# A change to a kernel

A Trainium2 kernel in raw Bass. Each change is traced through the code before it is run; then its result is given, and at the end why.

## The inputs

From the reference program:

~~~python
kernel_name = 'mk_macaron_d1_jaxref_r8_f735e7'
_drawn_inputs = setup_inputs
def setup_inputs(seed: int=0):
    np.random.seed(seed)
    _w = jnp.asarray
    def _L0_attn_setup():
        import jax, jax.numpy as jnp
        import numpy as np
        D_MODEL = 128
        N_HEADS = 16
        D_HEAD = D_MODEL // N_HEADS
        EPS = 1e-06
        B, N = (1, 256)
        def _phi(x):
            return jax.nn.elu(x) + 1.0
        def _split_heads(y, b, n):
            return y.reshape(b, n, N_HEADS, D_HEAD).transpose(0, 2, 1, 3)
        key = jax.random.key(seed)
        ks = jax.random.split(key, 10)
        s = 1.0 / np.sqrt(D_MODEL)
        return {'x': jax.random.normal(ks[0], (B, N, D_MODEL), dtype=jnp.float32), 'mask': jnp.tril(jnp.ones((N, N), dtype=bool)), 'Wq': jax.random.normal(ks[1], (D_MODEL, D_MODEL), dtype=jnp.float32) * s, 'bq': jax.random.normal(ks[2], (D_MODEL,), dtype=jnp.float32) * s, 'Wk': jax.random.normal(ks[3], (D_MODEL, D_MODEL), dtype=jnp.float32) * s, 'bk': jax.random.normal(ks[4], (D_MODEL,), dtype=jnp.float32) * s, 'Wv': jax.random.normal(ks[5], (D_MODEL, D_MODEL), dtype=jnp.float32) * s, 'bv': jax.random.normal(ks[6], (D_MODEL,), dtype=jnp.float32) * s, 'Wo': jax.random.normal(ks[7], (D_MODEL, D_MODEL), dtype=jnp.float32) * s, 'bo': jax.random.normal(ks[8], (D_MODEL,), dtype=jnp.float32) * s}
    _L0_attn_in = _L0_attn_setup()
    def _L0_ffn_setup():
        import jax, jax.numpy as jnp
        import numpy as np
        NUM_EXPERTS = 8
        TOP_K = 2
        B, S, D, DF = (4, 256, 128, 512)
        key = jax.random.key(seed)
        ks = jax.random.split(key, 5)
        scale_in = 1.0 / np.sqrt(D)
        scale_ff = 1.0 / np.sqrt(DF)
        return {'x': jax.random.normal(ks[0], (B, S, D), dtype=jnp.float32), 'Wg': jax.random.normal(ks[1], (D, NUM_EXPERTS), dtype=jnp.float32) * scale_in, 'W1': jax.random.normal(ks[2], (NUM_EXPERTS, D, DF), dtype=jnp.float32) * scale_in, 'b1': jnp.zeros((NUM_EXPERTS, DF), dtype=jnp.float32), 'W2': jax.random.normal(ks[3], (NUM_EXPERTS, DF, D), dtype=jnp.float32) * scale_ff, 'b2': jnp.zeros((NUM_EXPERTS, D), dtype=jnp.float32)}
    _L0_ffn_in = _L0_ffn_setup()
    _d = {'L0_attn_x': _L0_attn_in['x'], 'L0_attn_mask': _L0_attn_in['mask'], 'L0_attn_Wq': _L0_attn_in['Wq'], 'L0_attn_bq': _L0_attn_in['bq'], 'L0_attn_Wk': _L0_attn_in['Wk'], 'L0_attn_bk': _L0_attn_in['bk'], 'L0_attn_Wv': _L0_attn_in['Wv'], 'L0_attn_bv': _L0_attn_in['bv'], 'L0_attn_Wo': _L0_attn_in['Wo'], 'L0_attn_bo': _L0_attn_in['bo'], 'L0_ffn_Wg': _L0_ffn_in['Wg'], 'L0_ffn_W1': _L0_ffn_in['W1'], 'L0_ffn_b1': _L0_ffn_in['b1'], 'L0_ffn_W2': _L0_ffn_in['W2'], 'L0_ffn_b2': _L0_ffn_in['b2']}
    _x0 = _d['L0_attn_x']
    _d['L0_attn_x'] = jax.random.normal(jax.random.fold_in(jax.random.key(seed), 1), (1, 2048, 128), dtype=_x0.dtype)
    del _x0
    return _d
def setup_inputs(seed=0):
    import zlib
    import numpy as np
    out = dict(_drawn_inputs(seed))
    spreads = {'L0_ffn_b1': (0.0, 0.1), 'L0_ffn_b2': (0.0, 0.1)}
    factors = {'L0_attn_bq': 22.089, 'L0_attn_bk': 26.072, 'L0_attn_Wq': 3.116}
    for name, (base, spread) in spreads.items():
        noise = np.random.default_rng([zlib.crc32(name.encode()), seed]).standard_normal(out[name].shape)
        drawn = base * np.exp(spread * noise) if base else spread * noise
        out[name] = jnp.asarray(drawn.astype(out[name].dtype))
    for name, factor in factors.items():
        out[name] = (out[name] * factor).astype(out[name].dtype)
    return out
~~~

## The kernel

This version passes the check below. Parts that the changes do not touch are left out, as marked.

~~~python
from contextlib import ExitStack
import concourse.bass as bass
from concourse import mybir
F32 = mybir.dt.float32
F32R = mybir.dt.float32r
BF16 = mybir.dt.bfloat16
I32 = mybir.dt.int32
U32 = mybir.dt.uint32
ALU = mybir.AluOpType
ACT = mybir.ActivationFunctionType
AX = mybir.AxisListType
P = 128
RING = 3
def at_least(eng, sem, value):
    if isinstance(value, int) and value <= 0:
        return
    eng.wait_ge(sem, value)
def macaron_kernel(nc, x_d, Wa, ba, Wg, W1b, W2, b2, out_d):
    T, D = x_d.shape[1], x_d.shape[2]
    E, DF = W2.shape[0], W2.shape[1]
    H, DH = 16, D // 16
    NT = T // P
    FC = DF // P
    TOPK = 2
    NS = (TOPK * T + E * (P - 1)) // P
    QD = 3 * D
# ... lines 27 to 33 stand in the diff
    ACT_HOTS = ((18, 25), (25, 32))
    FIRST = T
    assert D == P and NS % RING == 0 and T & (T - 1) == 0
    with ExitStack() as ctx:
        def sb(name, shape, dt=F32):
            return ctx.enter_context(nc.sbuf_tensor(name, shape, dt))
        def sem(name):
            return ctx.enter_context(nc.semaphore(name))
        banks = ctx.enter_context(nc.psum_tensor("banks", [P, 8, 512], F32))
        ident = sb("ident", [P, P])
# ... lines 44 to 49 left out
        before = sb("before", [P, E, E])
# ... lines 51 to 64 left out
        b2_blk = sb("b2_blk", [P, NT, P])
# ... lines 66 to 74 left out
        stats = sb("stats", [P, NT, 6])
# ... lines 76 to 108 left out
        w_all = sb("w_all", [P, NT, E])
        w_allT = sb("w_allT", [P, P])
# ... lines 111 to 128 left out
        gap_exp = sb("gap_exp", [P, NT])
        gap_den = sb("gap_den", [P, NT])
        half_w = sb("half_w", [P, TOPK, NT])
        xg = sb("xg", [P, RING, P])
        xgT = sb("xgT", [P, RING, P])
        h_pre = sb("h_pre", [P, RING, DF])
# ... lines 135 to 140 stand in the diff
        expo = sb("expo", [P, 2, 2 * P])
        qk = sb("qk", [P, 2, 2 * P])
        vx = sb("vx", [P, 2, VE, H])
        qT = sb("qT", [P, 2, P])
        kv = sb("kv", [P, 2, DH, P])
        state = sb("state", [P, H * VE])
# ... lines 147 to 153 left out
        mT = sb("mT", [P, 2, P])
        xn_rows = [nc.dram_tensor(f"xn_rows{f}", [T, D], F32).ap() for f in range(2)]
        y_rows = [nc.dram_tensor(f"y_rows{f}", [FIRST + TOPK * T + NS * P, D], F32).ap() for f in range(2)]
        x_in = [sem(f"x_in{c}") for c in range(NC)]
        wg_in, w2_in, b2_in, attn_in = map(sem, ("wg_in", "w2_in", "b2_in", "attn_in"))
        w1b_in = [sem(f"w1b_in{r}") for r in range(RING)]
# ... lines 160 to 166 stand in the diff
        dve_step = sem("dve_step")
        var_ready, std_ready, shift_ready = sem("var_ready"), sem("std_ready"), sem("shift_ready")
        xn_ready, xn_stored = sem("xn_ready"), sem("xn_stored")
        xnT_ps, xnT_sb, logits_ps = sem("xnT_ps"), sem("xnT_sb"), sem("logits_ps")
        chosen_ready, counts_ps, before_ps = sem("chosen_ready"), sem("counts_ps"), sem("before_ps")
        stats_ready = sem("stats_ready")
# ... lines 173 to 179 stand in the diff
        gap_ready, gap_exp_ready = sem("gap_ready"), sem("gap_exp_ready")
        gathered = [sem(f"gathered{r}") for r in range(RING)]
        scattered = [sem(f"scattered{r}") for r in range(RING)]
        xg_ps, xg_sb, h_ps, h_biased, h_gelu = map(sem, ("xg_ps", "xg_sb", "h_ps", "h_biased", "h_gelu"))
        y_ps, y_sb = map(sem, ("y_ps", "y_sb"))
        y_loaded = [[sem(f"y_loaded{k}_{c}") for c in range(NC)] for k in range(TOPK)]
        xa_sb, xa_ps, xaT_sb, qkv_ps = map(sem, ("xa_sb", "xa_ps", "xaT_sb", "qkv_ps"))
        neg_sb, exp_sb, v_sb, phi_sb = map(sem, ("neg_sb", "exp_sb", "v_sb", "phi_sb"))
        qT_ps, qT_sb, kv_sb, prefix_ps = map(sem, ("qT_ps", "qT_sb", "kv_sb", "prefix_ps"))
        state_ps, state_sb, raw_sb = map(sem, ("state_ps", "state_sb", "raw_sb"))
        prod_sb, local_sb, nd_sb, den_sb, rden_sb = map(sem, ("prod_sb", "local_sb", "nd_sb", "den_sb", "rden_sb"))
        merged_sb, m_ps, mT_sb, proj_ps, x_attn = map(sem, ("merged_sb", "m_ps", "mT_sb", "proj_ps", "x_attn"))
        x_final, out_stored = sem("x_final"), sem("out_stored")
        spare_ready, own_ready = sem("spare_ready"), sem("own_ready")
        end_ready, past_step = sem("end_ready"), sem("past_step")
        xg_bank = banks[:, 0, 0:P]
        def y_bank(r): return banks[:, 5 + r, 0:P]
# ... lines 197 to 202 stand in the diff
            return banks[:, bank, first:first + NT * E]
        def parts_done(f, k):
            return len(PARTS[0]) * f + k + 1
        before_bank = banks[:, 7, 0:NT * E]
        count_bank = banks[:, 1, 0:E]
        back_bank = banks[:, 0, 0:2 * NS]
        prefix_bank = banks[:, 0:3, 0:VE // 3 * P]
        qkv_bank = banks[:, 4, 0:QD]
        xa_bank, qT_bank, xn_bank = banks[:, 5, 0:P], banks[:, 5, P:2 * P], banks[:, 4, QD:QD + P]
        def xn_tail_bank(t): return banks[:, (1, 2, 4, 5)[t % 4], 0:P]
        inter_bank = banks[:, 3, 0:H * VE]
        proj_bank, m_bank = banks[:, 6, 0:P], banks[:, 6, P:2 * P]
        state_bank = banks[:, 7, 0:H * VE]
        def slots(eng, body):
            for r in range(RING):
                body(r, r)
            with eng.Fori(1, NS // RING - 1) as j:
# ... lines 220 to 225 left out
        def _(sp):
            x_v = x_d[0].rearrange("(t p) d -> p t d", p=P)
            for c in range(NC):
# ... lines 229 to 236 left out
            for f in range(2):
                rows = xn_rows[f].rearrange("(p s) d -> p s d", p=P)
                for c in range(NC):
# ... lines 240 to 253 left out
                for c in range(NC):
                    for k in range(TOPK):
                        sp.dma_start(y_back[:, k, c * CH:(c + 1) * CH, :],
                                     back_rows[k, :, c * CH:(c + 1) * CH, :]).then_inc(y_loaded[k][c], 16)
            out_v = out_d[0].rearrange("(t p) d -> p t d", p=P)
            for c in range(NC):
                sp.wait_ge(x_final, CH * (c + 1))
                sp.dma_start(out_v[:, c * CH:(c + 1) * CH, :], x[:, c * CH:(c + 1) * CH, :]).then_inc(out_stored, 16)
            sp.wait_ge(out_stored, 16 * NC)
        @block.gpsimd
        def _(pool):
            g = nc.gpsimd
            g.memset(ident[:, :], 0.0).then_inc(const_step, 1)
# ... lines 267 to 271 left out
            g.affine_select(out=ident[:, :], in_=ident[:, :], compare_op=ALU.not_equal, fill=1.0, base=0,
# ... lines 273 to 311 left out
            g.tensor_tensor(b2_blk[:, :, :], b2_rep[:, :].unsqueeze(1).to_broadcast([P, NT, P]),
                            tile_mask[:, :].unsqueeze(2).to_broadcast([P, NT, P]), ALU.mult).then_inc(b2_blk_ready, 1)
            def ffn_moves(f):
# ... lines 315 to 318 left out
                for k, n in enumerate((E // 2, E // 4, E // 8)):
                    pool.wait_ge(past_step, (E + 3) * f + E + k)
                    g.tensor_tensor(past[:, 0:n, :], past[:, 0:n, :], past[:, n:2 * n, :], ALU.add).then_inc(past_step, 1)
                pool.wait_ge(past_step, (E + 3) * f + E + 3)
                g.tensor_scalar(expert_i[:, :], past[:, 0, :], float(E - 1), None, ALU.min).then_inc(experts_ready, 1)
                g.tensor_scalar(expert_w[:, :], past[:, 0, :], float(E - 1), float(DF), ALU.min, ALU.mult).then_inc(expert_w_ready, 1)
                pool.wait_ge(xn_stored, 16 * NC * (f + 1))
                pool.wait_ge(table_ready, f + 1)
                lag = 7
                for n in range(NS + lag):
# ... lines 329 to 336 left out
                        pool.wait_ge(dst_ready, f + 1)
                    if i >= 0:
                        pool.wait_ge(y_sb, NS * f + i + 1)
                        g.indirect_dma_start(
                            out=y_rows[f][:, :],
# ... lines 342 to 352 stand in the diff
                pool.wait_ge(v_sb, i + 1)
                at_least(pool, prefix_ps, i - 1)
                k4 = qk[:, r, P:2 * P].rearrange("p (h d) -> p h d", h=H).unsqueeze(1).to_broadcast([P, DH, H, DH])
                v4 = vx[:, r, 0:DH, :].unsqueeze(3).to_broadcast([P, DH, H, DH])
                o4 = kv[:, r, :, :].rearrange("p e (h d) -> p e h d", h=H)
                g.tensor_tensor(o4, k4, v4, ALU.mult).then_inc(kv_sb, 1)
            def ln3_moments(b):
                t = b * CH
                pool.wait_ge(stats_ready, NT + t + CH)
                at_least(pool, ln3_ready, b)
                st = stats[:, t:t + CH, :]
                g.tensor_tensor(halves_3[:, :, :], st[:, :, 1:3], st[:, :, 4:6], ALU.add).then_inc(ln3_step, 1)
                g.tensor_tensor(apart_3[:, :], st[:, :, 1], st[:, :, 4], ALU.subtract).then_inc(ln3_step, 1)
                pool.wait_ge(ln3_step, b * 7 + 2)
                g.tensor_tensor(halves_3[:, :, :], halves_3[:, :, :], halves_scale[:, :, :], ALU.mult).then_inc(ln3_step, 1)
                g.tensor_tensor(apart_quarter_3[:, :], apart_3[:, :], quarter[:, :], ALU.mult).then_inc(ln3_step, 1)
                pool.wait_ge(ln3_step, b * 7 + 4)
                g.tensor_tensor(apart_3[:, :], apart_3[:, :], apart_quarter_3[:, :], ALU.mult).then_inc(ln3_step, 1)
                g.tensor_tensor(var_3[:, :], halves_3[:, :, 1], eps[:, :], ALU.add).then_inc(ln3_step, 1)
                pool.wait_ge(ln3_step, b * 7 + 6)
                g.tensor_tensor(var_3[:, :], var_3[:, :], apart_3[:, :], ALU.add).then_inc(ln3_step, 1)
            def ln3_roots(b):
# ... lines 375 to 378 left out
                g.tensor_tensor(shift_3[:, t:t + CH], halves_3[:, :, 0], rstd_3[:, t:t + CH], ALU.mult).then_inc(ln3_ready, 1)
            def add_bo(j):
                pool.wait_ge(xa_sb, 2 * j + 2)
                x2 = x[:, 2 * j:2 * j + 2, :]
                g.tensor_tensor(x2, x2, w_fold[:, QD:].unsqueeze(1).to_broadcast([P, 2, P]), ALU.add).then_inc(bo_added, 1)
            def own_heads(i):
                pool.wait_ge(raw_sb, i + 1)
                pool.wait_ge(inter_ps, i + 1)
                g.tensor_tensor(state[:, :], state_raw[:, :], head_mask[:, :, :].rearrange("p e h -> p (e h)"),
# ... lines 388 to 395 stand in the diff
                if i > CH and i % CH == 3:
                    ln3_moments(i // CH - 1)
                if i > 2 * CH and i % CH == 1:
                    ln3_roots(i // CH - 2)
                if 0 < i:
                    own_heads(i - 1)
            ln3_roots(NC - 2)
            ln3_moments(NC - 1)
            ln3_roots(NC - 1)
            ffn_moves(1)
        @block.scalar
        def _(act):
            s = nc.scalar
            def ffn(f):
                if f == 0:
                    for half in range(2):
# ... lines 412 to 414 left out
                        for c in range(half * NC // 2, (half + 1) * NC // 2):
                            act.wait_ge(xnT_ps, c + 1)
                            s.copy(xnT[:, c * CH * P:(c + 1) * CH * P], xnT_bank(c)).then_inc(xnT_sb, 1)
                if f == 0:
                    act.wait_ge(fold_ps, 1)
                    s.copy(wg_mid[:, :], banks[:, 1, 0:E]).then_inc(fold_sb, 1)
                    s.copy(w_fold[:, :], banks[:, 7, :]).then_inc(fold_sb, 1)
                act.wait_ge(lo_ready, f + 1)
                for k, (a, b) in enumerate(ACT_HOTS):
                    for q in range(a, b):
                        ins = s.activation(off[:, q, :], lane_no[:, :], ACT.Square, scale=-1.0, bias=lo_f[:, q:q + 1])
                    ins.then_inc(off_ready, 1)
                    act.wait_ge(off_ready, len(ACT_HOTS) * f + k + 1)
                    s.activation(lo_hot[:, a:b, :], off[:, a:b, :], ACT.Relu, scale=-1.0,
# ... lines 429 to 431 left out
                s.activation(gap_exp[:, :], gap[:, :], ACT.Exp).then_inc(gap_exp_ready, 1)
                s.activation(warm[:, f, 1:2], tri[:, 0:1], ACT.Gelu_apprx_tanh)
                base = NS * f
                def rows(i, r):
                    act.wait_ge(xg_ps, base + i + 1)
                    at_least(act, h_ps, base + i - RING + 1)
                    s.copy(xgT[:, r, :], xg_bank).then_inc(xg_sb, 1)
                def step(i, r, lead=True):
                    if lead:
                        rows(i + 2, (r + 2) % RING)
# ... lines 442 to 460 stand in the diff
                s.activation(xn[:, t, :], x[:, t, :], ACT.Identity,
                             bias=shift_3[:, t:t + 1], scale=rstd_3[:, t:t + 1]).then_inc(xn_ready, 1)
            def turned_3(t, bank):
# ... lines 464 to 471 stand in the diff
            def pre(i):
                r = i % 2
                act.wait_ge(xa_ps, i + 1)
                at_least(act, qkv_ps, i - 1)
                s.copy(xaT[:, r, :], xa_bank).then_inc(xaT_sb, 1)
                act.wait_ge(qkv_ps, i + 1)
                at_least(act, exp_sb, i - 1)
                s.activation(neg[:, r, :], qkv_bank[:, 0:2 * P], ACT.Relu, scale=-1.0).then_inc(neg_sb, 1)
                at_least(act, kv_sb, i - 1)
                at_least(act, state_ps, i - 1)
                s.copy(vx[:, r, 0:DH, :], qkv_bank[:, 2 * P:QD].rearrange("p (h d) -> p d h", h=H)).then_inc(v_sb, 1)
                if i >= 4:
                    turned_3(i - 4, xn_bank)
                act.wait_ge(neg_sb, i + 1)
                at_least(act, phi_sb, i - 1)
                s.activation(expo[:, r, :], neg[:, r, :], ACT.Exp, scale=-1.0).then_inc(exp_sb, 1)
            def post(i):
                act.wait_ge(m_ps, i + 1)
# ... lines 490 to 496 stand in the diff
            pre(1)
            norm(2)
            NORM_LAG = 2 * CH + 3
            for i in range(NT):
                act.wait_ge(qT_ps, i + 1)
                at_least(act, inter_ps, i - 1)
                s.copy(qT[:, i % 2, :], qT_bank).then_inc(qT_sb, 1)
# ... lines 504 to 509 left out
                if i + 1 < NT:
                    act.wait_ge(state_ps, i + 1)
                    at_least(act, state_sb, i)
                    s.copy(state_raw[:, :], state_bank).then_inc(raw_sb, 1)
# ... lines 514 to 524 left out
        def _(dve):
            v = nc.vector
            steps = [0]
            def link(ins):
                steps[0] += 1
                ins.then_inc(dve_step, 1)
                dve.wait_ge(dve_step, steps[0])
            def variance(a, b, done):
                me, mo = stats[:, a:b, 1], stats[:, a:b, 4]
                v.tensor_tensor(m_sum[:, a:b], me, mo, ALU.add).then_inc(dve_step, 1)
                v.tensor_tensor(v_sum[:, a:b], stats[:, a:b, 2], stats[:, a:b, 5], ALU.add).then_inc(dve_step, 1)
                steps[0] += 2
                link(v.tensor_tensor(m_dif[:, a:b], me, mo, ALU.subtract))
                v.tensor_scalar(mean[:, a:b], m_sum[:, a:b], 0.5, None, ALU.mult).then_inc(dve_step, 1)
                steps[0] += 1
                link(v.scalar_tensor_tensor(out=v_dif[:, a:b], in0=m_dif[:, a:b], scalar=0.25, in1=m_dif[:, a:b],
                                            op0=ALU.mult, op1=ALU.mult))
# ... lines 542 to 548 stand in the diff
                dve.wait_ge(shift_step, k + 1)
                v.tensor_scalar(shift[:, a:b], shift[:, a:b], 1.0, None, ALU.add).then_inc(shift_ready, 1)
            def gate_and_route(f):
                if f == 0:
                    dve.wait_ge(consts, 13)
                    v.tensor_scalar(lane_half[:, :], own_lane[:, :], 1, None, ALU.logical_shift_right).then_inc(own_ready, 1)
                    v.tensor_scalar(lane_odd[:, :], own_lane[:, :], 1, None, ALU.bitwise_and).then_inc(own_ready, 1)
                    dve.wait_ge(own_ready, 2)
                    for k in range(TOPK):
                        v.tensor_scalar(own_half[:, k:k + 1], lane_half[:, :], float((k + 1) * P // 2), None,
                                        ALU.add).then_inc(own_ready, 1)
                    v.tensor_scalar(own_odd[:, :], lane_odd[:, :], float(NT), None, ALU.mult).then_inc(own_ready, 1)
                    dve.wait_ge(own_ready, 5)
                    link(v.tensor_scalar(pair_no[:, :, :], tile_no[:, :, :], own_odd[:, 0:1], None, ALU.add))
                for k, (a, b) in enumerate(PARTS[f]):
                    n = b - a
                    dve.wait_ge(logits_ps, parts_done(f, k))
                    link(v.tensor_copy(logit[:, a:b, :].rearrange("p t e -> p (t e)"),
# ... lines 567 to 578 left out
                    link(v.tensor_reduce(rank[:, a:b, :], beats[:, a:b, :, :], AX.X, ALU.add))
# ... lines 580 to 582 left out
                link(v.tensor_scalar(is_rank[:, 1, :, :], rank[:, :, :], 1.0, None, ALU.is_equal))
                dve.wait_ge(counts_ps, f + 1)
                link(v.tensor_scalar(filled[:, :], count_bank, float(P - 1), None, ALU.add))
                link(v.tensor_scalar(tiles_of[:, :], filled[:, :], 7, None, ALU.logical_shift_right))
                link(v.tensor_tensor(below[:, :, :], before[:, :, :],
                                     tiles_of[:, :].unsqueeze(1).to_broadcast([P, E, E]), ALU.mult))
                link(v.tensor_reduce(first_tile[:, :], below[:, :, :], AX.X, ALU.add))
                v.tensor_tensor(end_tile[:, :], first_tile[:, :], tiles_of[:, :], ALU.add).then_inc(end_ready, 1)
                dve.wait_ge(before_ps, f + 1)
                link(v.scalar_tensor_tensor(out=slot[:, :, :], in0=first_tile[:, :].unsqueeze(1).to_broadcast([P, NT, E]),
                                            scalar=float(P), in1=before_bank.rearrange("p (t e) -> p t e", e=E),
                                            op0=ALU.mult, op1=ALU.add))
                link(v.tensor_tensor(picked[:, :, :, :], is_rank[:, :, :, :],
                                     slot[:, :, :].unsqueeze(1).to_broadcast([P, TOPK, NT, E]), ALU.mult))
                with nc.allow_low_precision(reason="whole numbers below 2 ** 24, summed in float32"):
                    link(v.tensor_reduce(pos_i[:, :], picked[:, :, :, :].rearrange("p k t e -> p (k t) e"),
                                         AX.X, ALU.add))
                v.tensor_scalar(hi_i[:, :], pos_i[:, :], 7, None, ALU.logical_shift_right).then_inc(dve_step, 1)
                steps[0] += 1
                link(v.tensor_scalar(lo_i[:, :], pos_i[:, :], P - 1, None, ALU.bitwise_and))
# ... lines 603 to 608 left out
                for k in range(TOPK):
                    v.tensor_scalar(hi_val[:, k * NT:(k + 1) * NT, 0, :], hi_hot[:, k * NT:(k + 1) * NT, :],
                                    own_half[:, k:k + 1], None, ALU.mult).then_inc(hot_ready, 1)
                for k in range(TOPK):
                    v.tensor_tensor(hi_val[:, k * NT:(k + 1) * NT, 1, :], hi_hot[:, k * NT:(k + 1) * NT, :],
                                    pair_no[:, :, :], ALU.mult).then_inc(hot_ready, 1)
# ... lines 615 to 619 left out
                link(v.tensor_copy(pair_no_of[:, :], back_bank[:, NS:2 * NS]))
                link(v.scalar_tensor_tensor(out=pair_row[:, :], in0=back_bank[:, 0:NS], scalar=float(2 * NT),
                                            in1=pair_no_of[:, :], op0=ALU.mult, op1=ALU.add))
# ... lines 623 to 625 left out
                link(v.scalar_tensor_tensor(out=empty[:, :], in0=pair_row[:, :], scalar=0.0, in1=spare_row[:, :],
                                            op0=ALU.is_equal, op1=ALU.mult))
                v.tensor_tensor(dst_row[:, :], pair_row[:, :], empty[:, :], ALU.add).then_inc(dst_ready, 1)
                both = logit[:, :, :].unsqueeze(1).to_broadcast([P, TOPK, NT, E])
                link(v.tensor_tensor(picked[:, :, :, :], is_rank[:, :, :, :], both, ALU.mult))
                link(v.tensor_reduce(top[:, :, :], picked[:, :, :, :], AX.X, ALU.add))
                if f == 0:
                    v.tensor_tensor(gap[:, :], top[:, 1, :], top[:, 0, :], ALU.subtract).then_inc(gap_ready, 1)
                else:
                    link(v.tensor_tensor(gap[:, :], top[:, 1, :], top[:, 0, :], ALU.subtract))
                    dve.wait_ge(ln3_ready, NC)
                    v.tensor_tensor(gap[:, :], gap[:, :], rstd_3[:, :], ALU.mult).then_inc(gap_ready, 1)
# ... lines 638 to 644 stand in the diff
            def experts(f):
                base = NS * f
                def hidden(i, r):
                    dve.wait_ge(h_ps, base + i + 1)
                    at_least(dve, h_gelu, base + i - RING + 1)
                    v.tensor_tensor(h_pre[:, r, :].rearrange("p (c n) -> p c n", c=FC),
                                    h_bank(r).rearrange("p (c n) -> p c n", c=FC),
                                    w1b[:, r, DF:DF + FC].unsqueeze(2).to_broadcast([P, FC, P]),
                                    ALU.add).then_inc(h_biased, 1)
                def output(j, r):
# ... lines 655 to 657 left out
                    v.tensor_copy(y_tile[:, r, :], y_bank(r)).then_inc(y_sb, 1)
# ... lines 659 to 663 left out
                with dve.Fori(1, NS // RING) as j:
# ... lines 665 to 668 left out
                output(NS // RING - 1, RING - 1)
            def phi(i):
                dve.wait_ge(exp_sb, i + 1)
                at_least(dve, local_sb, i - 1)
                at_least(dve, kv_sb, i - 1)
                at_least(dve, state_ps, i - 1)
# ... lines 675 to 710 stand in the diff
            def start_half(half):
                a, b = half * NT // 2, (half + 1) * NT // 2
                for t in range(a, b):
                    if t % CH == 0:
                        dve.wait_ge(x_in[t // CH], 16)
                    v.bn_stats(stats[:, t, :], x[:, t, :]).then_inc(dve_step, 1)
                steps[0] += b - a
                dve.wait_ge(dve_step, steps[0])
                variance(a, b, var_ready)
                dve.wait_ge(std_ready, half + 1)
                link(v.reciprocal(rstd[:, a:b], std[:, a:b]))
                for t in range(a, b):
                    v.tensor_scalar(xn[:, t, :], x[:, t, :], mean[:, t:t + 1], rstd[:, t:t + 1],
                                    ALU.subtract, ALU.mult).then_inc(xn_ready, 1)
# ... lines 725 to 729 left out
            def attend(i):
# ... lines 731 to 734 left out
                v.tensor_tensor(prod[:, :].rearrange("p (b e n) -> p b e n", b=3, n=P),
                                prefix_bank.rearrange("p b (e n) -> p b e n", n=P), q4, ALU.mult).then_inc(prod_sb, 1)
                dve.wait_ge(prod_sb, i + 1)
                at_least(dve, nd_sb, i)
                v.tensor_reduce(local[:, :, :].rearrange("p e h -> p (e h)"),
                                prod[:, :].rearrange("p (g d) -> p g d", d=DH), AX.X, ALU.add).then_inc(local_sb, 1)
                dve.wait_ge(local_sb, i + 1)
                dve.wait_ge(inter_ps, i + 1)
                v.tensor_tensor(nd[:, :, :].rearrange("p e h -> p (e h)"), inter_bank,
                                local[:, :, :].rearrange("p e h -> p (e h)"), ALU.add).then_inc(nd_sb, 1)
# ... lines 745 to 747 left out
                v.tensor_scalar(den[:, :], nd[:, DH, :], ATT_EPS, None, ALU.add).then_inc(den_sb, 1)
                dve.wait_ge(den_sb, i + 1)
                v.reciprocal(rden[:, :], den[:, :]).then_inc(rden_sb, 1)
                if i:
                    moments(i - 1)
                dve.wait_ge(rden_sb, i + 1)
# ... lines 754 to 761 stand in the diff
                v.tensor_tensor(x[:, i, :], proj_bank, x[:, i, :], ALU.add).then_inc(x_attn, 1)
            def moments(i):
                dve.wait_ge(x_attn, i + 1)
                v.bn_stats(stats[:, i, :], x[:, i, :]).then_inc(stats_ready, 1)
            for i in range(NT):
                if i + 1 < NT:
# ... lines 768 to 773 left out
        def _(pe):
            mm = nc.tensor.matmul
            def keep_warm(n, bank=6):
                for _ in range(n):
                    mm(banks[:, bank, :], blank[:, 0:P], blank[:, :], start=True, stop=True)
            pe.wait_ge(blank_ready, 1)
            pe.wait_ge(consts, 13)
            def gate():
                def turn(c):
                    for t in range(c * CH, (c + 1) * CH):
                        pe.wait_ge(xn_ready, t + 1)
                        last = pe.transpose(xnT_bank(c)[:, (t % CH) * P:(t % CH + 1) * P], xn[:, t, :], ident[:, :])
                    last.then_inc(xnT_ps, 1)
                def logits(c):
# ... lines 788 to 790 left out
                    for t in range(c * CH, (c + 1) * CH):
                        last = mm(bank[:, t * E:(t + 1) * E], xnT[:, t * P:(t + 1) * P], wg[:, :], start=True, stop=True)
                    if (c + 1) * CH == PARTS[0][k][1]:
                        last.then_inc(logits_ps, 1)
                pe.wait_ge(wg_in, 16)
                for c in range(0, NC, 2):
# ... lines 797 to 802 left out
                mm(banks[:, 1, 0:E], center[:, :], wg[:, :], start=True, stop=True)
                mm(banks[:, 7, 0:QD], per_feature[:, :], bias[:, 0:QD], start=True, stop=False)
                mm(banks[:, 7, 0:QD], center[:, :], w_attn[:, 0:QD], start=False, stop=True)
                mm(banks[:, 7, QD:], tri[0:1, :], bias[:, QD:], start=True, stop=True).then_inc(fold_ps, 1)
                pe.wait_ge(fold_sb, 2)
            def route(f):
                for k, (a, b) in enumerate(PARTS[f]):
                    pe.wait_ge(chosen_ready, parts_done(f, k))
                    for t in range(a, b):
                        last = mm(count_bank, ones_bf[:, :], chosen[:, t, :], start=(t == 0), stop=(t == NT - 1))
                    if b == NT:
                        last.then_inc(counts_ps, 1)
                    for t in range(a, min(b, NT - 1)):
                        left = NT - 1 - t
                        mm(before_bank[:, (t + 1) * E:], ones_bf[:, :],
                           chosen[:, t, :].unsqueeze(1).to_broadcast([P, left, E]), start=(t == 0),
                           stop=False, skip_group_check=True)
                mm(before_bank, strict_bf[:, :], chosen[:, :, :].rearrange("p t e -> p (t e)"),
                   start=False, stop=True, skip_group_check=True).then_inc(before_ps, 1)
                keep_warm(WARM_COUNTS)
                pe.wait_ge(hi_ready, 2 * f + 1)
                keep_warm(WARM_HOTS)
                pe.wait_ge(hot_ready, (4 + len(HOTS)) * f + 4)
                groups = (ACT_HOTS[0], HOTS[0], HOTS[1], ACT_HOTS[1], HOTS[2])
                for a, b in groups:
# ... lines 828 to 831 left out
                    for q in range(a, b):
                        last = mm(back_bank, lo_hot[:, q, :], hi_val[:, q, :, :].rearrange("p a s -> p (a s)"),
                                  start=(q == groups[0][0]), stop=(q == groups[-1][1] - 1))
                last.then_inc(back_ps, 1)
                keep_warm(WARM_INVERSE)
            def experts(f):
                base = NS * f
                pe.wait_ge(table_ready, f + 1)
                keep_warm(WARM_EXPERTS)
# ... lines 841 to 843 left out
                def hidden(j, r, ahead):
# ... lines 845 to 850 left out
                    for c in range(FC):
                        last = mm(h_bank(q)[:, c * P:(c + 1) * P], w1b[:, q, c * P:(c + 1) * P], xgT[:, q, :],
                                  start=True, stop=True)
                    last.then_inc(h_ps, 1)
                def output(i, r):
                    col = pe.value_load(expert_w[0:1, bass.ds(i, 1)], min_val=0, max_val=(E - 1) * DF)
                    pe.wait_ge(h_gelu, base + i + 1)
                    at_least(pe, y_sb, base + i - RING + 1)
                    for c in range(FC):
                        last = mm(y_bank(r), h_act[:, r, c * P:(c + 1) * P], w2[:, bass.ds(col + c * P, P)],
                                  start=(c == 0), stop=(c == FC - 1))
                    last.then_inc(y_ps, 1)
                def transposed_rows(j, r, ahead):
# ... lines 864 to 867 left out
                    pe.transpose(xg_bank, xg[:, slot_r, :], ident[:, :]).then_inc(xg_ps, 1)
                def step(j, r, last=False):
                    i = j * RING + r
                    if not (last and r + 2 >= RING):
                        transposed_rows(j, r, 2)
                    if not (last and r + 1 >= RING):
                        hidden(j, r, 1)
                    if not (isinstance(i, int) and i == 0):
                        output(i - 1, (r - 1) % RING)
# ... lines 877 to 900 stand in the diff
            wqkv = w_fold[:, 0:QD]
            def turn_3(t, bank):
                pe.wait_ge(x_attn, t + 1)
                at_least(pe, xnT_sb, NC + t)
                pe.transpose(bank, x[:, t, :], ident[:, :]).then_inc(xnT_ps, 1)
            def gate_3(t, part=0, done=False):
                pe.wait_ge(xnT_sb, NC + t + 1)
                last = mm(logit_bank(1, part)[:, t * E:(t + 1) * E], xnT[:, (t % 2) * P:(t % 2 + 1) * P], wg_mid[:, :],
                          start=True, stop=True)
                if done:
                    last.then_inc(logits_ps, 1)
            def turn_x(i):
# ... lines 913 to 915 left out
                pe.transpose(xa_bank, xa[:, i % 2, :], ident[:, :]).then_inc(xa_ps, 1)
            def project(i):
# ... lines 918 to 922 left out
                mm(qkv_bank, xaT[:, i % 2, :], wqkv, start=True, stop=True).then_inc(qkv_ps, 1)
            def turn_m(i):
                pe.wait_ge(merged_sb, i + 1)
                at_least(pe, x_attn, i)
                pe.transpose(m_bank, merged[:, i % 2, :], ident[:, :]).then_inc(m_ps, 1)
            def out_proj(i):
                pe.wait_ge(mT_sb, i + 1)
                mm(proj_bank, mT[:, i % 2, :], w_attn[:, QD:], start=True, stop=True).then_inc(proj_ps, 1)
            def attn(i):
                r = i % 2
                lead = i + 2 < NT
# ... lines 934 to 939 stand in the diff
                for b in range(2):
                    mm(prefix_bank[:, b, :], tri[:, :], kv[:, r, b * n:(b + 1) * n, :].rearrange("p e n -> p (e n)"),
                       start=True, stop=True)
                mm(prefix_bank[:, 2, 0:2 * P], tri[:, :], kv[:, r, 2 * n:, :].rearrange("p e n -> p (e n)"),
                   start=True, stop=True)
                mm(prefix_bank[:, 2, 2 * P:], tri[:, :], qk[:, r, P:2 * P], start=True, stop=True).then_inc(prefix_ps, 1)
# ... lines 946 to 955 left out
                mm(inter_bank, qT[:, r, :], state[:, :], start=True, stop=True).then_inc(inter_ps, 1)
                if i:
                    out_proj(i - 1)
                if lead:
                    project(i + 2)
                if i + 1 < NT:
                    mm(state_bank, qk[:, r, P:2 * P], vx[:, r, :, :].rearrange("p e h -> p (e h)"),
                       start=(i == 0), stop=True, skip_group_check=True).then_inc(state_ps, 1)
# ... lines 964 to 970 stand in the diff
                project(i)
                if i == 0:
                    keep_warm(WARM_PROJECT)
            for i in range(NT):
                attn(i)
# ... lines 976 to 986 left out
def kernel(**inputs):
# ... lines 988 to 993 left out
    E, D, DF = W1.shape
# ... lines 995 to 1007 left out
~~~

## The check

Each version is built for the chip and then run in the instruction-level simulator with its race detector on. The run must end, and the outputs must be finite and agree with the reference within bounds. A version can fail by a data race, a semaphore race, a deadlock, NaN or inf, wrong values, a read of memory that it has not written, or a refusal by the build. The simulator fills memory that was never written with NaN and refuses most reads of bytes that still belong to an earlier tile.

## Change 1, to the kernel above

~~~diff
--- before.py
+++ after.py
@@ -27,7 +27,7 @@
     VE = DH + 1
     LN_EPS, ATT_EPS = 1e-5, 1e-6
     CH = 4
-    WARM_COUNTS, WARM_HOTS, WARM_INVERSE, WARM_EXPERTS, WARM_ATTENTION, WARM_PROJECT = 8, 4, 4, 8, 9, 4
+    WARM_COUNTS, WARM_HOTS, WARM_INVERSE, WARM_EXPERTS, WARM_ATTENTION, WARM_PROJECT, WARM_PREFIX = 8, 4, 4, 8, 4, 4, 8
     NC = NT // CH
     KT = TOPK * NT
     HOTS = ((0, 8), (8, 14), (14, 18))
@@ -135,6 +135,7 @@
         h_act = sb("h_act", [P, RING, DF])
         y_tile = sb("y_tile", [P, RING, P])
         y_back = sb("y_back", [P, TOPK, NT, P])
+        diag = sb("diag", [P, NT, P])
         xa = sb("xa", [P, 2, P])
         xaT = sb("xaT", [P, 2, P])
         neg = sb("neg", [P, 2, 2 * P])
@@ -160,7 +161,7 @@
         experts_ready, expert_w_ready = sem("experts_ready"), sem("expert_w_ready")
         b2_blk_ready, w_all_ready, w_allT_ps, w_allT_sb = map(
             sem, ("b2_blk_ready", "w_all_ready", "w_allT_ps", "w_allT_sb"))
-        b2_ps, b2_added, x_mid = sem("b2_ps"), sem("b2_added"), sem("x_mid")
+        half_ready, diag_ready, mix_ps, x_mid = map(sem, ("half_ready", "diag_ready", "mix_ps", "x_mid"))
         const_step, consts, blank_ready = sem("const_step"), sem("consts"), sem("blank_ready")
         center_ready, fold_ps, fold_sb, bo_added = map(sem, ("center_ready", "fold_ps", "fold_sb", "bo_added"))
         shift_step = sem("shift_step")
@@ -173,7 +174,7 @@
         att_var, att_rstd, ln3_root, ln3_step, ln3_ready = map(
             sem, ("att_var", "att_rstd", "ln3_root", "ln3_step", "ln3_ready"))
         hi_ready = sem("hi_ready")
-        x_first, inter_ps = sem("x_first"), sem("inter_ps")
+        inter_ps = sem("inter_ps")
         hot_ready, back_ps, table_ready = sem("hot_ready"), sem("back_ps"), sem("table_ready")
         dst_ready = sem("dst_ready")
         lo_ready, off_ready, act_hot_ready = sem("lo_ready"), sem("off_ready"), sem("act_hot_ready")
@@ -197,6 +198,7 @@
         def h_bank(r): return banks[:, 2 + r, :]
         w_allT_bank = banks[:, 1, 0:P]
         def xnT_bank(c): return banks[:, 2 + c, :]
+        def mix_bank(c): return banks[:, (1, 2, 0, 3)[c], :]
         PARTS = (((0, NT // 2), (NT // 2, NT)), ((0, NT - 2), (NT - 2, NT)))
         def logit_bank(f, k):
             bank, first = (((6, 0), (0, 0)), ((3, H * VE), (0, 0)))[f][k]
@@ -342,11 +344,12 @@
                             out_offset=bass.IndirectOffsetOnAxis(ap=dst_row[:, i:i + 1], axis=0),
                             in_=y_tile[:, i % RING, :], in_offset=None,
                         ).then_inc(scattered[i % RING], 16)
-            def reciprocal_root(k, a, b):
-                pool.wait_ge(att_var, k + 1)
+            def reciprocal_root(k):
+                a, b = k * CH, (k + 1) * CH
+                pool.wait_ge(att_var, min(k, 1) + 1)
                 g.tensor_tensor(rstd[:, a:b], var[:, a:b], minus_half[:, a:b], ALU.pow).then_inc(att_rstd, 1)
             ffn_moves(0)
-            reciprocal_root(0, 0, CH)
+            reciprocal_root(0)
             def outer(i):
                 r = i % 2
                 pool.wait_ge(phi_sb, i + 1)
@@ -388,8 +391,9 @@
                                 ALU.mult).then_inc(state_sb, 1)
             for i in range(NT):
                 outer(i)
+                if i + 1 < NC:
+                    reciprocal_root(i + 1)
                 if i == 0:
-                    reciprocal_root(1, CH, NT)
                     pool.wait_ge(fold_sb, 2)
                 if i % 2 == 0:
                     add_bo(i // 2)
@@ -442,19 +446,28 @@
                     act.wait_ge(h_biased, base + i + 1)
                     at_least(act, y_ps, base + i - RING + 1)
                     s.activation(h_act[:, r, :], h_pre[:, r, :], ACT.Gelu_apprx_tanh).then_inc(h_gelu, 1)
+                def weights(t):
+                    s.activation(diag[:, t, :], ident[:, :], ACT.Copy, scale=half_w[:, 0, t:t + 1]).then_inc(diag_ready, 1)
                 rows(0, 0)
                 rows(1, 1)
-                for r in range(RING):
-                    step(r, r)
-                with act.Fori(1, NS // RING - 1) as j:
+                step(0, 0)
+                act.wait_ge(w_allT_ps, f + 1)
+                s.copy(w_allT[:, :], w_allT_bank).then_inc(w_allT_sb, 1)
+                step(1, 1)
+                step(2, 2)
+                act.wait_ge(half_ready, f + 1)
+                for t in range(NT):
+                    step(RING + t, t % RING)
+                    weights(t)
+                for i in range(RING + NT, 2 * RING + NT - 1):
+                    step(i, i % RING)
+                with act.Fori((2 * RING + NT - 1) // RING, NS // RING - 1) as j:
                     for r in range(RING):
                         step(j * RING + r, r)
                 for r in range(RING):
                     step(NS - RING + r, r, lead=(r + 2 < RING))
                 if f == 0:
                     s.activation(warm[:, f, 2:3], tri[:, 0:1], ACT.Exp)
-                act.wait_ge(w_allT_ps, f + 1)
-                s.copy(w_allT[:, :], w_allT_bank).then_inc(w_allT_sb, 1)
             ffn(0)
             def norm_3(t):
                 act.wait_ge(ln3_ready, t // CH + 1)
@@ -464,8 +477,8 @@
                 act.wait_ge(xnT_ps, NC + t + 1)
                 s.copy(xnT[:, (t % 2) * P:(t % 2 + 1) * P], bank).then_inc(xnT_sb, 1)
             def norm(i):
-                if i == CH:
-                    act.wait_ge(shift_ready, 2)
+                if i % CH == 0:
+                    act.wait_ge(shift_ready, i // CH + 1)
                 at_least(act, xa_ps, i - 1)
                 s.activation(xa[:, i % 2, :], x[:, i, :], ACT.Identity,
                              bias=shift[:, i:i + 1], scale=rstd[:, i:i + 1]).then_inc(xa_sb, 1)
@@ -490,7 +503,6 @@
                 at_least(act, proj_ps, i - 1)
                 s.copy(mT[:, i % 2, :], m_bank).then_inc(mT_sb, 1)
             act.wait_ge(consts, 13)
-            act.wait_ge(shift_ready, 1)
             norm(0)
             norm(1)
             pre(0)
@@ -542,7 +554,8 @@
                 link(v.scalar_tensor_tensor(out=v_dif[:, a:b], in0=v_sum[:, a:b], scalar=1.0 / D, in1=v_dif[:, a:b],
                                             op0=ALU.mult, op1=ALU.add))
                 v.tensor_scalar(var[:, a:b], v_dif[:, a:b], LN_EPS, None, ALU.add).then_inc(done, 1)
-            def attention_shift(k, a, b):
+            def attention_shift(k):
+                a, b = k * CH, (k + 1) * CH
                 dve.wait_ge(att_rstd, k + 1)
                 v.scalar_tensor_tensor(out=shift[:, a:b], in0=mean[:, a:b], scalar=-1.0, in1=rstd[:, a:b],
                                        op0=ALU.mult, op1=ALU.mult).then_inc(shift_step, 1)
@@ -638,7 +651,8 @@
                 dve.wait_ge(gap_exp_ready, f + 1)
                 link(v.tensor_scalar(gap_den[:, :], gap_exp[:, :], 1.0, 2.0, ALU.add, ALU.mult))
                 link(v.reciprocal(half_w[:, 0, :], gap_den[:, :]))
-                link(v.tensor_tensor(half_w[:, 1, :], half_w[:, 0, :], gap_exp[:, :], ALU.mult))
+                v.tensor_tensor(half_w[:, 1, :], half_w[:, 0, :], gap_exp[:, :], ALU.mult).then_inc(half_ready, 1)
+                dve.wait_ge(half_ready, f + 1)
                 link(v.tensor_tensor(w_pair[:, :, :, :], is_rank[:, :, :, :],
                                      half_w[:, :, :].unsqueeze(3).to_broadcast([P, TOPK, NT, E]), ALU.mult))
                 v.tensor_tensor(w_all[:, :, :], w_pair[:, 0, :, :], w_pair[:, 1, :, :], ALU.add).then_inc(w_all_ready, 1)
@@ -675,36 +689,27 @@
                 v.scalar_tensor_tensor(out=qk[:, i % 2, :], in0=qkv_bank[:, 0:2 * P], scalar=0.0, in1=expo[:, i % 2, :],
                                        op0=ALU.max, op1=ALU.add).then_inc(phi_sb, 1)
             def combine(f):
+                def moments_2(c):
+                    dve.wait_ge(x_mid, (c + 1) * CH)
+                    for t in range(c * CH, (c + 1) * CH):
+                        v.bn_stats(stats[:, t, :], x[:, t, :]).then_inc(stats_ready, 1)
                 for c in range(NC):
-                    dve.wait_ge(b2_ps, NC * f + c + 1)
-                    xc = x[:, c * CH:(c + 1) * CH, :].rearrange("p t d -> p (t d)")
-                    v.tensor_tensor(xc, banks[:, 2 + c, :], xc, ALU.add).then_inc(b2_added, 1)
-                for t in range(NT):
-                    if t % CH == 0:
-                        dve.wait_ge(y_loaded[0][t // CH], 16 * (f + 1))
-                        dve.wait_ge(b2_added, NC * f + t // CH + 1)
-                        for u in range(t, t + CH):
-                            v.scalar_tensor_tensor(out=x[:, u, :], in0=y_back[:, 0, u, :],
-                                                   scalar=half_w[:, 0, u:u + 1], in1=x[:, u, :],
-                                                   op0=ALU.mult, op1=ALU.add).then_inc(x_first, 1)
-                        dve.wait_ge(y_loaded[1][t // CH], 16 * (f + 1))
-                    dve.wait_ge(x_first, NT * f + t + 1)
-                    v.scalar_tensor_tensor(out=x[:, t, :], in0=y_back[:, 1, t, :],
-                                           scalar=half_w[:, 1, t:t + 1], in1=x[:, t, :],
-                                           op0=ALU.mult, op1=ALU.add).then_inc(x_final if f else x_mid, 1)
-                    if f == 0 and t:
-                        dve.wait_ge(x_mid, t)
-                        v.bn_stats(stats[:, t - 1, :], x[:, t - 1, :]).then_inc(stats_ready, 1)
-                        if t == CH:
-                            dve.wait_ge(stats_ready, CH)
-                            variance(0, CH, att_var)
-                    if f == 0 and t == NT - 3:
+                    dve.wait_ge(mix_ps, NC * f + c + 1)
+                    dve.wait_ge(y_loaded[1][c], 16 * (f + 1))
+                    for t in range(c * CH, (c + 1) * CH):
+                        v.scalar_tensor_tensor(out=x[:, t, :], in0=y_back[:, 1, t, :], scalar=half_w[:, 1, t:t + 1],
+                                               in1=mix_bank(c)[:, (t % CH) * P:(t % CH + 1) * P],
+                                               op0=ALU.mult, op1=ALU.add).then_inc(x_final if f else x_mid, 1)
+                    if f == 0 and c == 1:
+                        attention_shift(0)
+                    if f == 0:
+                        moments_2(c)
+                    if f == 0 and c == 0:
+                        dve.wait_ge(stats_ready, CH)
+                        variance(0, CH, att_var)
+                    if f == 0 and c == NC - 2:
                         phi(0)
-                    if f == 0 and t == 2 * CH - 2:
-                        attention_shift(0, 0, CH)
                 if f == 0:
-                    dve.wait_ge(x_mid, NT)
-                    v.bn_stats(stats[:, NT - 1, :], x[:, NT - 1, :]).then_inc(stats_ready, 1)
                     dve.wait_ge(stats_ready, NT)
                     variance(CH, NT, att_var)
             v.memset(blank[:, :], 0.0).then_inc(blank_ready, 1)
@@ -754,8 +759,8 @@
                 at_least(dve, m_ps, i - 1)
                 v.tensor_tensor(merged[:, r, :].rearrange("p (h d) -> p d h", h=H), nd[:, 0:DH, :],
                                 rden[:, :].unsqueeze(1).to_broadcast([P, DH, H]), ALU.mult).then_inc(merged_sb, 1)
-                if i == 0:
-                    attention_shift(1, CH, NT)
+                if i + 1 < NC:
+                    attention_shift(i + 1)
             def residual(i):
                 dve.wait_ge(bo_added, i // 2 + 1)
                 dve.wait_ge(proj_ps, i + 1)
@@ -877,24 +882,36 @@
                 transposed_rows(0, 0, 0)
                 hidden(0, 0, 0)
                 transposed_rows(0, 1, 0)
-                for r in range(RING):
-                    step(0, r)
+                def mix_start(c):
+                    mm(mix_bank(c), w_allT[:, :], b2_blk[:, c * CH:(c + 1) * CH, :].rearrange("p t n -> p (t n)"),
+                       start=True, stop=False, skip_group_check=True)
+                    for t in range(c * CH, (c + 1) * CH):
+                        mm(mix_bank(c)[:, (t % CH) * P:(t % CH + 1) * P], ident[:, :], x[:, t, :],
+                           start=False, stop=False, skip_group_check=True)
+                step(0, 0)
+                pe.wait_ge(w_all_ready, f + 1)
+                pe.transpose(w_allT_bank, w_all[:, :, :].rearrange("p t e -> p (t e)"), ident[:, :]).then_inc(w_allT_ps, 1)
+                step(0, 1)
+                if f == 0:
+                    pe.wait_ge(b2_blk_ready, 1)
+                pe.wait_ge(w_allT_sb, f + 1)
+                mix_start(0)
+                step(0, 2)
                 with pe.Fori(1, NS // RING - 1) as j:
                     for r in range(RING):
                         step(j, r)
                 for r in range(RING):
                     step(NS // RING - 1, r, last=True)
                 output(NS - 1, (NS - 1) % RING)
-                if f == 0:
-                    pe.wait_ge(b2_blk_ready, 1)
-                pe.wait_ge(w_all_ready, f + 1)
-                pe.transpose(w_allT_bank, w_all[:, :, :].rearrange("p t e -> p (t e)"), ident[:, :]).then_inc(w_allT_ps, 1)
-                pe.wait_ge(w_allT_sb, f + 1)
-                pe.wait_ge(y_sb, NS * (f + 1))
+                for c in range(1, NC):
+                    mix_start(c)
+                pe.wait_ge(diag_ready, NT * (f + 1))
                 for c in range(NC):
-                    last = mm(banks[:, 2 + c, :], w_allT[:, :],
-                              b2_blk[:, c * CH:(c + 1) * CH, :].rearrange("p t n -> p (t n)"), start=True, stop=True)
-                    last.then_inc(b2_ps, 1)
+                    pe.wait_ge(y_loaded[0][c], 16 * (f + 1))
+                    for t in range(c * CH, (c + 1) * CH):
+                        last = mm(mix_bank(c)[:, (t % CH) * P:(t % CH + 1) * P], diag[:, t, :], y_back[:, 0, t, :],
+                                  start=False, stop=True, skip_group_check=True)
+                    last.then_inc(mix_ps, 1)
             gate()
             route(0)
             experts(0)
@@ -934,6 +951,9 @@
                 pe.wait_ge(phi_sb, i + 1)
                 pe.wait_ge(xaT_sb, min(i + 2, NT))
                 pe.transpose(qT_bank, qk[:, r, 0:P], ident[:, :]).then_inc(qT_ps, 1)
+                if i == 0:
+                    keep_warm(WARM_PREFIX)
+                    pe.wait_ge(x_mid, NT)
                 pe.wait_ge(kv_sb, i + 1)
                 at_least(pe, prod_sb, i)
                 n = VE // 3
@@ -964,7 +984,7 @@
                 if not lead:
                     pe.wait_ge(phi_sb, NT)
                     turn_3(i - 2, xn_bank)
-            pe.wait_ge(x_mid, 1)
+            pe.wait_ge(y_sb, NS)
             keep_warm(WARM_ATTENTION)
             for i in range(2):
                 turn_x(i)
~~~

### Trace

1. The hunks, in order.
 - Constants: `WARM_ATTENTION` goes from 9 to 4, and `WARM_PREFIX` 8 is new.
 - `diag` [P, NT, P] fp32 is new, 8 KiB per partition.
 - Semaphores: `b2_ps`, `b2_added` and `x_first` go; `half_ready`, `diag_ready` and `mix_ps` come.
 - `mix_bank(c)` maps c = 0..3 to banks 1, 2, 0, 3.
 - Pool: `reciprocal_root(k)` now runs per chunk of 4 tiles, four times.
 - ACT: `weights(t)` writes `diag`; the `w_allT` copy moves after `step(0, 0)`; more of the expert loop is unrolled.
 - ACT `norm`: it waits `shift_ready` at every chunk.
 - DVE: `attention_shift(k)` per chunk; `half_ready` replaces a link; `combine` is rewritten.
 - PE: `mix_start`, an early transpose of `w_all`, diagonal matmuls, an `x_mid` wait in `attn(0)`, and `y_sb` in place of `x_mid` before attention.

2. Sizes and the ACT loop. T = 2048, so NT = 16 and NC = 4. NS = (4096 + 1016) // 128 = 39, and 39 % 3 = 0. `step(RING + t, t % RING)` covers i = 3..18 with slots 0,1,2,...,0, each equal to i % 3. Then `range(19, 21)` gives 19 and 20. The `Fori` begins at 21 // 3 = 7 and ends before 12, giving i = 21..35. The tail is 36..38. Every i appears once. Semaphore count is unchanged. The SBUF total cannot be formed because many allocations are left out; the growth is 8 KiB against roughly 208 KiB usable.

3. Does the early `w_allT` path deadlock? DVE issues `w_all_ready` at the end of `gate_and_route`, before `experts`, and its `gap_exp_ready` input comes from ACT before `rows(0, 0)`. PE does `step(0, 0)`: transpose of row 2, then hidden of row 1. From ACT these need only `rows(0)`, `rows(1)`. ACT `step(0, 0)` needs `xg_ps` 3, which that PE step supplies, and `h_biased` 1 from DVE. PE then transposes into `w_allT_bank`; ACT waits `w_allT_ps` f+1 and copies. PE `step(0, 1)` needs `h_gelu` 1, produced before that copy. `pe.wait_ge(w_allT_sb, f + 1)` is then met. No cycle.

4. Is bank 1 safe through the expert loop? `mix_start(0)` sets `start=True` over all 512 columns of bank 1, and the later parts use `start=False`. The Trainium skill's PSUM page says a second first-matmul in the same bank would clear the written bits over the whole bank. In the loop `xg_bank` is bank 0, `h_bank` is 2..4, and `y_bank` is 5..7. `keep_warm` uses bank 6, and none is in the loop shown. ACT's read of bank 1 is closed by `w_allT_sb`. `count_bank`, also bank 1, was read by DVE before `w_all_ready`. Bank 1 keeps its bits.

5. Are banks 2, 0 and 3 free for `mix_start(1..3)`? They follow `output(NS - 1, ...)`, which waits `h_gelu` base+39. ACT's gelu 39 followed `h_biased` base+39, so DVE's reads of `h_bank` are finished. ACT's gelu 39 also follows its last `xg_sb` copy out of bank 0. The removed `y_sb` wait protected bank 5, formerly `banks[:, 2 + 3, :]`; no mix bank is 5, 6 or 7. Closed.

6. Are the values right? The start matmul gives w·b2 per tile as before. `ident` times `x[:, t, :]` adds x. `diag[:, t, :]` is identity with row p scaled by `half_w[p, 0, t]`, so its matmul adds w0·y0. DVE then computes y1·w1 plus the bank. The sum equals the old four terms, and all are fp32. Each 128-column part ends with `stop=True`. The DVE instruction has one PSUM input, within the PSUM page's limit of one.

7. Who writes `diag` and `half_w` before use? `half_w[:, 0, :]` is linked, then `half_w[:, 1, :]` increments `half_ready`; ACT waits f+1. `steps` stays consistent, since `half_ready` has its own wait. PE waits `diag_ready` 16·(f+1), exactly sixteen per pass. In pass 1 ACT rewrites `diag` after chains that run from `mix_ps` through DVE and `shift_ready`. `ACT.Copy` with a `[P, 1]` scale is an ACTIVATE with a per-partition scale operand, and the ScalarE page allows pointer scales; Copy is in every table set. How the builder treats Copy with such a scale is not printed.

8. Is `x` ordered for PE's new reads? In pass 0, DVE read every x tile after `x_in`, and PE waited `xn_ready` up to 16, so the loads are visible. In pass 1, PE waits `x_attn` in `turn_3`; the tail calls for the last tiles are left out, but their logits must precede routing. The writes of x in `combine` follow `mix_ps`, after PE's reads. `y_back[:, 0]` is read by PE after `y_loaded[0][c]`; `y_back[:, 1]` by DVE after `y_loaded[1][c]`. SP issues both without a wait on mixing in the printed lines. Closed.

9. Does `combine(0)` hang at the attention handover?
 - c = 0: tiles 0..3, statistics, `variance(0, CH, att_var)` gives `att_var` 1. Pool's root 0 waits `min(0, 1) + 1` = 1 and gives `att_rstd` 1.
 - c = 1: `attention_shift(0)` gives `shift_ready` 1; ACT does norm 0, norm 1, pre 0.
 - c = 2: `phi(0)` waits `exp_sb` 1, which needs PE `turn_x(0)` and `project(0)`. These come before `attn(0)`, gated by `y_sb` 39 and by ACT's norm 0 and pre 0. PE's diagonal matmuls are already issued.
 - c = 3: it needs `mix_ps` 4 and brings `x_mid` to 16.
 `project(1)` may hold for `phi_sb` 1, which c = 2 supplies. `attn(0)` then waits `x_mid` 16, and nothing in c = 3 needs `attn(0)`. No cycle.

10. Does attention collide with mix banks still read by DVE? Before `x_mid` 16, PE writes bank 5 (`xa_bank`, `qT_bank`), bank 4 (`qkv_bank`) and bank 6 (warming). DVE reads 1, 2, 0, 3. Old `y_bank` reads in 5 and 6 are closed by `pe.wait_ge(y_sb, NS)`, and the `h_bank` 4 read by step 5. `prefix_bank` 0..2 and `inter_bank` 3 come after `pe.wait_ge(x_mid, NT)`. The added `keep_warm(WARM_PREFIX)` precedes any `m_bank` or `proj_bank` use. Closed.

11. The four roots and shifts. Pool issues root 1 after `outer(0)`, waiting `att_var` 2; root 2 after `outer(1)`; root 3 after `outer(2)`. DVE calls `attention_shift(1..3)` at the end of `attend(0..2)`, waiting `att_rstd` 2, 3, 4. Root 2 precedes `own_heads(0)` in its trip; root 3 follows it, and that needs `raw_sb` 1 and `inter_ps` 1, available by then. `shift_ready` reaches 2, 3, 4 for norm 4, 8, 12. The norm 4 dependence on `attend(0)` already existed; norm 8 and 12 wait on `attend(1)` and `attend(2)`, in earlier trips.

12. Do `add_bo` and statistics race on x? `add_bo(0)` waits `xa_sb` 2, which follows `shift_ready` 1, after chunk 0's statistics. `add_bo(2)` waits `xa_sb` 6, after `shift_ready` 2, itself after all `stats_ready` 16. Each of these semaphores has one incrementing engine. Closed.

13. Weighing. No certain or possible fault was found in the printed lines. The riskiest access is the attention writing banks 0..3 while DVE drains the mixes; it is closed by `pe.wait_ge(x_mid, NT)`. Residual risk lies in the Copy scale operand, the space total and the lines left out. The forecast is a pass.

Verdict before the run: it passes the check (chance of passing: 86 in 100).

### Result

The version passed the check. It also gave the right result on a Trainium2 chip.

## Why change 1 passed

A near version failed with a data race:

~~~text
PsumBankConflict: PSUM bank conflict (core 0): PE WRITE(banks) and the earlier DVE READ(banks) both use PSUM bank 0, partitions 0-31, and nothing orders them: the earlier instruction is DVE instruction #242 and engine PE is only synchronized with DVE instructions through #238.
[cut]
~~~

From that version to this one:

~~~diff
--- before.py
+++ after.py
@@ -199,5 +199,5 @@
         w_allT_bank = banks[:, 1, 0:P]
         def xnT_bank(c): return banks[:, 2 + c, :]
-        def mix_bank(c): return banks[:, (1, 2, 3, 0)[c], :]
+        def mix_bank(c): return banks[:, (1, 2, 0, 3)[c], :]
         PARTS = (((0, NT // 2), (NT // 2, NT)), ((0, NT - 2), (NT - 2, NT)))
         def logit_bank(f, k):
@@ -954,4 +954,5 @@
                 if i == 0:
                     keep_warm(WARM_PREFIX)
+                    pe.wait_ge(x_mid, NT)
                 pe.wait_ge(kv_sb, i + 1)
                 at_least(pe, prod_sb, i)
~~~

The riskiest place is the handover to attention. `combine(0)` drains banks 1, 2, 0 and 3 on DVE, while `attn(0)` writes `prefix_bank` (banks 0 to 2) and then `inter_bank` (bank 3).

PE's `phi_sb` wait covers DVE only as far as `phi(0)`, which runs after chunk 2. Chunk 3's four reads come after it. `pe.wait_ge(x_mid, NT)` stands before the first prefix matmul, and all sixteen `x_mid` increments come from the instructions that read the mix banks.

The near version lacked that wait and gave bank 0 to chunk 3. Its message reports a PE write against DVE read #242 in bank 0, with PE synchronized only through #238. Likely #238 is `phi(0)`, #242 is the last of chunk 3's reads, and the write is the first prefix matmul.

The passing order reads bank 0 in chunk 2, before `phi(0)`; the wait also covers bank 3. Either edit alone was not run. By the code, the wait alone orders every bank.

In the kernel before the change, the PSUM reads of all four chunks came before the first `x_mid` increment, so `pe.wait_ge(x_mid, 1)` ahead of attention protected them, and `phi_sb` came later still. Change 1 replaced that wait with `pe.wait_ge(y_sb, NS)`. The deciding rule, that two engines' accesses to one bank and quadrant must be ordered, comes from the message and the Trainium skill's PSUM page.

The trace in hindsight. The forecast was right. Step 10 decided it: it named the banks DVE still reads and closed them with `x_mid`; step 9 showed that this wait makes no cycle. 

The result settles step 7's doubt about Copy with a scale operand and step 2's space total, since the version built, passed and was right on a chip. Step 8 leaned on left-out lines for the last turns and for SP's rewriting of `y_back` in the second pass. Steps 9 and 11 leaned on left-out waits in `project` and on unprinted `norm` calls.

To carry over. When a PSUM reader is moved later on its engine, recheck whether the semaphore that used to cover its bank still comes after the last read. Here the old wait for `x_mid` 1 covered all the old reads, but neither it nor `phi_sb` would cover chunk 3's new ones.
